# A change to a kernel

A Trainium2 kernel in raw Bass. Each change is traced through the code before it is run; then its result is given, and at the end why.

## The inputs

From the reference program:

~~~python
kernel_name = 'mk_gnn_resnorm_d2_gnn_r32_6c8cea'
~~~

The reference program's inputs, by name, type and shape:

~~~text
x: float32 [3125, 128]
src: int32 [103125]
dst: int32 [103125]
edge_attr_3: float32 [103125, 3]
edge_weight: float32 [103125]
L0_gnn_Wq: float32 [128, 128]
L0_gnn_bq: float32 [128]
L0_gnn_Wk: float32 [128, 128]
L0_gnn_bk: float32 [128]
L0_gnn_Wv: float32 [128, 128]
L0_gnn_bv: float32 [128]
L0_gnn_Wskip: float32 [128, 128]
L0_gnn_bskip: float32 [128]
L0_gnn_Wout: float32 [128, 128]
L0_gnn_bout: float32 [128]
L0_gnn_ln1_w: float32 [128]
L0_gnn_ln1_b: float32 [128]
L0_gnn_W1: float32 [512, 128]
L0_gnn_b1: float32 [512]
L0_gnn_W2: float32 [128, 512]
L0_gnn_b2: float32 [128]
L0_gnn_ln2_w: float32 [128]
L0_gnn_ln2_b: float32 [128]
L1_gnn_W_up0: float32 [32, 32]
L1_gnn_W_up1: float32 [32, 32]
L1_gnn_mlp_w0: float32 [8, 64]
L1_gnn_mlp_b0: float32 [64]
L1_gnn_mlp_w1: float32 [64, 64]
L1_gnn_mlp_b1: float32 [64]
L1_gnn_mlp_w2: float32 [64, 128]
L1_gnn_mlp_b2: float32 [128]
L1_gnn_W_out0: float32 [64, 32]
L1_gnn_W_out1: float32 [64, 32]
~~~

## The kernel

This version passes the check below. Parts that the changes do not touch are left out, as marked.

~~~python
from contextlib import ExitStack
import concourse.bass as bass
from concourse import mybir
import numpy as np
P = 128
F32 = mybir.dt.float32
BF16 = mybir.dt.bfloat16
I32 = mybir.dt.int32
U32 = mybir.dt.uint32
ALU = mybir.AluOpType
ACT = mybir.ActivationFunctionType
AX = mybir.AxisListType
ET = mybir.EngineType
N, E, D, H, C, HID = 3125, 103125, 128, 4, 32, 512
EPS = 1e-5
NB = 8
QT = 4
SLOTS = 4
BODY = QT * SLOTS
ITERS = -(-E // (P * BODY))
NT = ITERS * BODY
TC = -(-NT // P)
TPAD = TC * P
NODE_TILES = -(-(N + P) // P)
NW = NODE_TILES * P
NCH = 7
CW = -(-N // (NCH * 2)) * 2
GE = NT * P // 16
BIG = 1e38
QC = QT * P
assert NCH * CW <= NW and CW <= 512 and NT * P >= E and TPAD >= NT
K_ID, K_IOTA, K_COL, K_NEGB, K_LN, K_EPS = 0, 128, 256, 257, 258, 259
K_N = 260
V_BSKIP, V_BOUT, V_L1W, V_L1B, V_L2W, V_L2B, V_B2, V_B1, V_MB0, V_MB1 = 0, 1, 2, 3, 4, 5, 6, 7, 11, 12
V_N = 13
W_SKIP, W_OUT, W_1, W_2, W_UP, W_M1, W_M2, W_OA, W_OB, W_M0 = 0, 128, 256, 768, 1280, 1408, 1536, 1664, 1792, 1920
W_N = 2048
def build(nc, a, out):
    with ExitStack() as ctx:
        def sb(name, shape, dt=F32):
            return ctx.enter_context(nc.sbuf_tensor(name, shape, dt))
        def sem(name):
            return ctx.enter_context(nc.semaphore(name))
        def slot_sems(name, n=SLOTS):
            return [sem(f"{name}{i}") for i in range(n)]
        def dram(name, shape, dt=F32):
            return nc.dram_tensor(name, shape, dt, kind="Internal").ap()
# ... lines 48 to 56 left out
        weights = sb("weights", [P, W_N])
# ... lines 58 to 63 left out
        rel = sb("rel", [P, NT])
# ... lines 65 to 67 left out
        acc = sb("acc", [P, 2, NW])
# ... lines 69 to 77 left out
        hot = sb("hot", [P, 2, QT, P])
# ... lines 79 to 83 left out
        b2rep = sb("b2rep", [P, QT, D], BF16)
        ones3 = sb("ones3", [P, P], BF16)
        ps = ctx.enter_context(nc.psum_tensor("ps", [P, 8, 512], F32))
        ident = consts[:, K_ID:K_ID + P]
        iota = consts[:, K_IOTA:K_IOTA + P]
        def vec(j, n=1):
            return vecs[:, j:j + n]
        def wt(off, n=P):
            return weights[:, off:off + n]
# ... lines 93 to 110 left out
        R = [arena[:, j * NW:(j + 1) * NW] for j in range(4)]
        hbuf = rows[:].rearrange("p a b c -> p (a b c)")
        MA = arena[:, 0:2 * QC].rearrange("p (b t f) -> p b t f", b=2, t=QT)
        MB = arena[:, 2 * QC:4 * QC].rearrange("p (b t f) -> p b t f", b=2, t=QT)
        h1s = arena[:, 4 * QC:6 * QC].rearrange("p (b n) -> p b n", b=2)
        h2s = arena[:, 6 * QC:8 * QC].rearrange("p (b n) -> p b n", b=2)
        embb = arena[:, 8 * QC:10 * QC].rearrange("p (b n) -> p b n", b=2)
# ... lines 118 to 132 left out
        v_in, exb_ready, hot_ready, msg_ready, sum_ready, acc_step = (
            slot_sems("v_in"), sem("exb_ready"), sem("hot_ready"), sem("msg_ready"), sem("sum_ready"), sem("acc_step"))
# ... lines 135 to 140 left out
        idx2_ready, g_in, e_in = sem("idx2_ready"), slot_sems("g_in"), slot_sems("e_in", 2)
        h1_mm, h1_sb, h2_mm, h2_sb, w_mm = sem("h1_mm"), sem("h1_sb"), sem("h2_mm"), sem("h2_sb"), sem("w_mm")
        hot2_ready, u_ready, vy_ready, t1_ready, t2_ready, w_used, msgs_ready, g_used = (
            sem("hot2_ready"), sem("u_ready"), sem("vy_ready"), sem("t1_ready"), sem("t2_ready"), sem("w_used"), sem("msgs_ready"), sem("g_used"))
        dist_ready = sem("dist_ready")
        sum2_ready, acc2_step, acc2_zero = sem("sum2_ready"), sem("acc2_step"), sem("acc2_zero")
        fin_mm, fin_out = sem("fin_mm"), sem("fin_out")
        def loop(eng, body):
            body(0, True)
            with eng.Fori(1, ITERS) as i:
                body(i, False)
        def node_cols(j):
            return slice(j * CW, (j + 1) * CW)
        dst_flat = a["dst_flat"]
        block = ctx.enter_context(nc.Block())
        @block.sync
        def _(sp):
            sp.dma_start(consts[:], a["consts"]).then_inc(ld["const"], 16)
            sp.dma_start(vecs[:], a["vecs"]).then_inc(ld["const"], 16)
            sp.dma_start(wqkv[:], a["wqkv"]).then_inc(ld["x"], 16)
            sp.dma_start(bqkv[:], a["bqkv"].partition_broadcast(P)).then_inc(ld["x"], 16)
# ... lines 162 to 165 left out
            for g in range(16):
                sp.dma_start(emb[g * NB:(g + 1) * NB, :], a["r_flat"][g * GE:(g + 1) * GE].partition_broadcast(NB)).then_inc(ld["r"], 16)
            sp.dma_start(weights[:], a["weights"]).then_inc(ld["const"], 16)
            sp.dma_start(yvec[:], a["attr_col"]).then_inc(ld["attr"], 16)
            sp.dma_start(b2f[0:1, 0, :], a["mlp_b2"]).then_inc(ld["const"], 16)
# ... lines 171 to 176 left out
            for g in range(16):
                sp.dma_start(emb_rows[:, g * GE:(g + 1) * GE], emb[g * NB:(g + 1) * NB, :]).then_inc(emb_out, 16)
            for b in range(2):
                sp.wait_ge(qkv_out[b], 32 * (NODE_TILES // 2))
# ... lines 181 to 183 left out
            def loads(i, first):
                for s in range(SLOTS):
                    if not first:
                        sp.wait_ge(qe_ready, SLOTS * i + s - SLOTS + 1)
                    _, base = nc.values_load_multi_w_load_instructions(
                        base_i[0:1, bass.ds(i * BODY + s * QT, QT)], engines=(ET.SP,), min_val=0, max_val=N,
                        skip_runtime_bounds_check_because="destinations are node numbers")
                    sp.dma_start(dstb[:, s, :], dst_flat[bass.ds((i * BODY + s * QT) * P, QC)].partition_broadcast(P)).then_inc(a_in[s], 16)
                    for k in range(QT):
                        sp.dma_start(qwin[:, s, k, :], q_tab[bass.ds(base[k], P), :]).then_inc(a_in[s], 16)
# ... lines 194 to 208 left out
            def loads_v(i, first):
                for s in range(SLOTS):
                    if not first:
                        sp.wait_ge(msg_ready, SLOTS * i + s - SLOTS + 1)
                    sp.dma_start(rows[:, s, :, 0:D], v_edges[:, bass.ds((i * BODY + s * QT) * D, QT * D)]
                                 .rearrange("p (t f) -> p t f", t=QT)).then_inc(v_in[s], 16)
# ... lines 215 to 219 left out
            def loads_e(i, first):
                for u in range(2):
                    if not first:
                        sp.wait_ge(h1_mm, 2 * i + u - 1)
                    for half in range(2):
                        sp.dma_start(embb[half * NB:(half + 1) * NB, u, :],
                                     emb_rows[:, bass.ds((i * BODY + (2 * u + half) * QT) * P, QC)]).then_inc(e_in[u], 16)
# ... lines 227 to 231 left out
            sp.wait_ge(fin_out, 16 * NCH)
        def gather_loop(pool, table, width, landed, ready, release):
            limit, zero = pool.alloc_register(f"limit_{width}"), pool.alloc_register(f"zero_{width}")
            pool.reg_mov(limit, N)
            pool.reg_mov(zero, 0)
            def body(i, first):
                for s in range(SLOTS):
                    pool.wait_ge(ready, SLOTS * i + s + 1)
                    if not first:
                        release(i, s)
                    pool.reg_add(limit, limit, zero)
                    for k in range(QT):
                        nc.gpsimd.indirect_dma_start(
                            rows[:, s, k, 0:width], None, table,
                            bass.IndirectOffsetOnAxis(idx[:, s, k:k + 1].bitcast(U32), 0),
                            bounds_check=limit).then_inc(landed[s], 16)
            loop(pool, body)
        @block.gpsimd
        def _(pool):
            for b in range(2):
                pool.wait_ge(qkv_out[b], 32 * (NODE_TILES // 2))
            def release_kv(i, s):
                pool.wait_ge(prod_ready, SLOTS * i + s - SLOTS + 1)
                pool.wait_ge(v_out[s], 16 * i)
            gather_loop(pool, kv_tab, 2 * D, kv_in, idx_ready, release_kv)
            def weighted(i, first):
                for s in range(SLOTS):
                    q = SLOTS * i + s
                    pool.wait_ge(exb_ready, q + 1)
                    pool.wait_ge(v_in[s], 16 * (i + 1))
                    if not first or s >= 2:
                        pool.wait_ge(sum_ready, q - 1)
                    nc.gpsimd.tensor_tensor(msg0[:, s % 2], rows[:, s, :, 0:D], exb[:, s % 2], ALU.mult).then_inc(msg_ready, 1)
            loop(pool, weighted)
            for b in range(2):
                pool.wait_ge(up_out[b], 16 * (NODE_TILES // 2))
            def release_up(i, s):
                pool.wait_ge(g_used, SLOTS * i + s - SLOTS + 1)
            gather_loop(pool, up_tab, D, g_in, idx2_ready, release_up)
        @block.tensor
        def _(pe):
            pe.wait_ge(ld["x"], 48)
            for t in range(NODE_TILES):
                if t >= 2:
                    pe.wait_ge(qkv_sb, t - 1)
                pe.matmul(ps[:, t % 2, 0:3 * D], xT[:, t * P:(t + 1) * P], wqkv[:], start=True, stop=True).then_inc(qkv_mm, 1)
            pe.wait_ge(qkv_sb, NODE_TILES)
            def queries(i, first):
                for s in range(SLOTS):
                    pe.wait_ge(hotT_ready, SLOTS * i + s + 1)
                    if not first:
                        pe.wait_ge(prod_ready, SLOTS * i + s - SLOTS + 1)
                    for k in range(QT):
                        mm = pe.matmul(ps[:, s, k * P:(k + 1) * P], hot[:, s % 2, k, :], qwin[:, s, k, :], start=True, stop=True)
                    mm.then_inc(qe_ready, 1)
            loop(pe, queries)
            pe.wait_ge(ld["const"], 64)
            pe.wait_ge(score_ready, SLOTS * ITERS)
            if TPAD > NT:
                pe.wait_ge(pad_zero, 1)
            for c in range(TC):
                if c >= 4:
                    pe.wait_ge(tr_sb, c - 3)
                for h in range(H):
                    mm = pe.transpose(ps[:, c % 4, h * P:(h + 1) * P], alpha[:, c * P:(c + 1) * P, h], ident)
                mm.then_inc(tr_mm, 1)
            pe.wait_ge(edge_cols, 2)
            pe.transpose(ps[0:2 * H * TC, 4, 0:P], small[:, P:P + 2 * H * TC], ident).then_inc(c_tr, 1)
# ... lines 300 to 303 left out
            for c in range(TC):
                if c >= 4:
                    pe.wait_ge(back_sb, c - 3)
                for h in range(H):
                    mm = pe.transpose(ps[:, c % 4, h * P:(h + 1) * P], sc_t[:, h, c * P:(c + 1) * P], ident)
                mm.then_inc(back_mm, 1)
            pe.wait_ge(back_sb, TC)
            def sums(i, first):
                for s in range(SLOTS):
                    pe.wait_ge(msg_ready, SLOTS * i + s + 1)
                    pe.wait_ge(hot_ready, SLOTS * i + s + 1)
                    if not first or s >= 2:
                        pe.wait_ge(acc_step, QT * (SLOTS * i + s - 1) + 1)
                    for k in range(QT):
                        for m, left in enumerate((msg0, exb)):
                            mm = pe.matmul(ps[:, 2 * (s % 2) + k // 2, (2 * (k % 2) + m) * P:(2 * (k % 2) + m + 1) * P],
                                           left[:, s % 2, k, :], hot[:, s % 2, k, :], start=True, stop=True)
                    mm.then_inc(sum_ready, 1)
            loop(pe, sums)
            def by_chunk(weight, x, wait, done, banks):
                for j in range(NCH):
                    wait(j)
                    pe.matmul(ps[:, banks[j % len(banks)], 0:CW], weight, x[:, node_cols(j)], start=True, stop=True).then_inc(done, 1)
            def skip_wait(j):
                if j == 0:
                    pe.wait_ge(acc_step, QT * SLOTS * ITERS + 1)
                if j >= 2:
                    pe.wait_ge(skip_sb, j - 1)
            by_chunk(wt(W_SKIP), xT, skip_wait, skip_mm, (0, 1))
            def out1_wait(j):
                pe.wait_ge(skip_sb, j + 1)
                if j >= 2:
                    pe.wait_ge(ln_in, j - 1)
            by_chunk(wt(W_OUT), R[0], out1_wait, out1_mm, (2, 3))
            def layer_norm(n):
                for j in range(NCH):
                    g = n * NCH + j
                    pe.wait_ge(ln_in, g + 1)
                    if g >= 2:
                        pe.wait_ge(centred, g - 1)
                    pe.matmul(ps[:, 4 + g % 2, 0:CW], ones_mean[:], R[1][:, node_cols(j)], start=True, stop=True).then_inc(mean_mm, 1)
                for j in range(NCH):
                    g = n * NCH + j
                    pe.wait_ge(squared, g + 1)
                    if g >= 2:
                        pe.wait_ge(std, g - 1)
                    pe.matmul(ps[:, 6 + g % 2, 0:CW], ones_mean[:], R[2][:, node_cols(j)], start=True, stop=True).then_inc(var_mm, 1)
            layer_norm(0)
            for j in range(NCH):
                pe.wait_ge(ln_out, j + 1)
                for m in range(HID // P):
                    n = j * 4 + m
                    if n >= 2:
                        pe.wait_ge(h_sb, n - 1)
                    pe.matmul(ps[:, n % 2, 0:CW], wt(W_1 + m * P), R[1][:, node_cols(j)], start=True, stop=True).then_inc(h_mm, 1)
                pe.wait_ge(h_sb, 4 * (j + 1))
                if j >= 2:
                    pe.wait_ge(ln_in, NCH + j - 1)
                for m in range(HID // P):
                    mm = pe.matmul(ps[:, 2 + j % 2, 0:CW], wt(W_2 + m * P), hbuf[:, ((j % 2) * 4 + m) * CW:((j % 2) * 4 + m + 1) * CW],
                                   start=(m == 0), stop=(m == HID // P - 1))
                mm.then_inc(mlp_mm, 1)
            layer_norm(1)
            layer_norm(2)
            pe.wait_ge(ln_out, 3 * NCH)
            for t in range(NODE_TILES):
                if t >= 2:
                    pe.wait_ge(up_sb, t - 1)
                pe.matmul(ps[:, t % 2, 0:D], xT[:, t * P:(t + 1) * P], wt(W_UP), start=True, stop=True).then_inc(up_mm, 1)
            pe.wait_ge(up_sb, NODE_TILES)
            def sum_quad(i, s, skip_used):
                pe.wait_ge(msgs_ready, SLOTS * i + s + 1)
                pe.wait_ge(hot2_ready, SLOTS * i + s + 1)
                if not skip_used:
                    pe.wait_ge(acc2_step, QT * (SLOTS * i + s - 1) + 1)
                for k in range(QT):
                    for m, left in enumerate((MA, MB)):
                        mm = pe.matmul(ps[:, 4 + 2 * (s % 2) + k // 2, (2 * (k % 2) + m) * P:(2 * (k % 2) + m + 1) * P],
                                       left[:, s % 2, k, :], hot[:, s % 2, k, :], start=True, stop=True)
                mm.then_inc(sum2_ready, 1)
            def mlp_unit(i, first):
                for u in range(2):
                    n = 2 * i + u
                    pe.wait_ge(e_in[u], 32 * (i + 1))
                    if not first or u:
                        pe.wait_ge(h1_sb, n)
                    pe.matmul(ps[:, 0, :], weights[0:2 * NB, W_M0:W_M0 + P], embb[0:2 * NB, u, :], start=True, stop=True).then_inc(h1_mm, 1)
                    pe.wait_ge(h1_sb, n + 1)
                    if not first or u:
                        pe.wait_ge(h2_sb, n)
                    pe.matmul(ps[:, 1, :], wt(W_M1), h1s[:, u, :], start=True, stop=True).then_inc(h2_mm, 1)
                    pe.wait_ge(h2_sb, n + 1)
                    for half in range(2):
                        s = 2 * u + half
                        if not first or s >= 2:
                            pe.wait_ge(w_used, SLOTS * i + s - 1)
                        pe.matmul(ps[:, 2 + s % 2, :], ones3[0:3, :], b2rep[0:3].rearrange("p t f -> p (t f)"),
                                  start=True, stop=False, skip_group_check=True)
                        for k in range(QT):
                            mm = pe.matmul(ps[:, 2 + s % 2, k * P:(k + 1) * P], h2s[64 * half:64 * half + 64, u, k * P:(k + 1) * P],
                                           weights[64 * half:64 * half + 64, W_M2:W_M2 + P], start=False, stop=True, skip_group_check=True)
                        mm.then_inc(w_mm, 1)
                        if not (first and s == 0):
                            sum_quad(i if s else i - 1, (s - 1) % SLOTS, first and s < 3)
            pe.wait_ge(prep, 6)
            loop(pe, mlp_unit)
            sum_quad(ITERS - 1, SLOTS - 1, False)
            for j in range(NCH):
                if j == 0:
                    pe.wait_ge(acc2_step, QT * SLOTS * ITERS + 1)
                if j >= 2:
                    pe.wait_ge(ln_in, 3 * NCH + j - 1)
                pe.matmul(ps[:, j % 2, 0:CW], wt(W_OA), acc[:, 0, node_cols(j)], start=True, stop=False)
                pe.matmul(ps[:, j % 2, 0:CW], wt(W_OB), acc[:, 1, node_cols(j)], start=False, stop=True).then_inc(fin_mm, 1)
            layer_norm(3)
        @block.scalar
        def _(act):
            act.wait_ge(r_clip, 3)
            act.wait_ge(ld["const"], 64)
            nc.scalar.activation(emb, emb, ACT.Square, bias=consts[:, K_NEGB:K_NEGB + 1], scale=float(NB - 1)).then_inc(r_sq, 1)
            act.wait_ge(r_sq, 1)
            nc.scalar.activation(emb, emb, ACT.Exp, bias=consts[:, K_LN:K_LN + 1], scale=-0.5).then_inc(r_exp, 1)
            act.wait_ge(yprep, 3)
            nc.scalar.activation(rel_tmp, rel_tmp, ACT.Sqrt).then_inc(yprep, 1)
            def indices(i, s, ready):
                nc.scalar.copy(idx[:, s, :], src_col[:, bass.ds(i * BODY + s * QT, QT)]).then_inc(ready, 1)
            act.wait_ge(ld["graph"], 48)
            for s in range(SLOTS):
                indices(0, s, idx_ready)
            def store_values(i, first):
                for s in range(SLOTS):
                    act.wait_ge(kv_in[s], 16 * QT * (i + 1))
                    act.dma_start(v_edges[:, bass.ds((i * BODY + s * QT) * D, QT * D)].rearrange("p (t f) -> p t f", t=QT),
                                  rows[:, s, :, D:2 * D]).then_inc(v_out[s], 16)
                    indices(i + 1, s, idx_ready)
# ... lines 439 to 448 left out
                act.wait_ge(back_mm, c + 1)
                nc.scalar.copy(alpha[:, c * P:(c + 1) * P, :].rearrange("p t h -> p h t"),
                               ps[:, c % 4, :].rearrange("p (h e) -> p h e", h=H)).then_inc(back_sb, 1)
            act.wait_ge(back_sb, TC)
            for s in range(SLOTS):
                act.wait_ge(v_out[s], 16 * ITERS)
            def spread(i, first):
                for s in range(SLOTS):
                    if not first or s >= 2:
                        act.wait_ge(sum_ready, SLOTS * i + s - 1)
                    nc.scalar.copy(exb[:, s % 2].rearrange("p t (h c) -> p (t h) c", h=H),
                                   alpha[:, bass.ds(i * BODY + s * QT, QT), :].rearrange("p t h -> p (t h)").unsqueeze(2)
                                   .to_broadcast([P, QT * H, C])).then_inc(exb_ready, 1)
            loop(act, spread)
            def layer_norm(n):
                for j in range(NCH):
                    act.wait_ge(centred, n * NCH + j + 1)
                    nc.scalar.activation(R[2][:, node_cols(j)], R[1][:, node_cols(j)], ACT.Square).then_inc(squared, 1)
                for j in range(NCH):
                    g = n * NCH + j
                    act.wait_ge(var_mm, g + 1)
                    nc.scalar.activation(R[2][:, node_cols(j)], ps[:, 6 + g % 2, 0:CW], ACT.Sqrt,
                                         bias=consts[:, K_EPS:K_EPS + 1]).then_inc(std, 1)
            layer_norm(0)
            for j in range(NCH):
                if j >= 2:
                    act.wait_ge(mlp_mm, j - 1)
                for m in range(HID // P):
                    n = 4 * j + m
                    act.wait_ge(h_mm, n + 1)
                    nc.scalar.activation(hbuf[:, ((j % 2) * 4 + m) * CW:((j % 2) * 4 + m + 1) * CW], ps[:, n % 2, 0:CW], ACT.Relu,
                                         bias=vec(V_B1 + m)).then_inc(h_sb, 1)
            layer_norm(1)
            layer_norm(2)
            for t in range(NODE_TILES):
                act.wait_ge(up_mm, t + 1)
                if t >= 2:
                    act.wait_ge(up_out[t % 2], 16 * (t // 2))
                nc.scalar.mul(work[:, t % 2, 0:D], ps[:, t % 2, 0:D], 1.0 / np.sqrt(32).item()).then_inc(up_sb, 1)
            act.wait_ge(acc2_zero, 2)
            for s in range(SLOTS):
                indices(0, s, idx2_ready)
            def one_hots(i, first, s):
                q = SLOTS * i + s
                if not first or s >= 2:
                    act.wait_ge(sum2_ready, q - 1)
                for k in range(QT):
                    op = nc.scalar.activation(hot[:, s % 2, k, :], iota, ACT.Square,
                                              bias=nrel[:, bass.ds(i * BODY + s * QT + k, 1)])
                op.then_inc(dist_ready, 1)
                act.wait_ge(dist_ready, q + 1)
                nc.scalar.activation(hot[:, s % 2], hot[:, s % 2], ACT.Relu, bias=1.0, scale=-1.0).then_inc(hot2_ready, 1)
            def silus(i, first):
                for u in range(2):
                    n = 2 * i + u
                    act.wait_ge(h1_mm, n + 1)
                    nc.scalar.activation(h1s[:, u, :], ps[:, 0, :], ACT.Silu, bias=vec(V_MB0)).then_inc(h1_sb, 1)
                    act.wait_ge(h2_mm, n + 1)
                    if not first:
                        act.wait_ge(w_mm, 2 * n - 2)
                    nc.scalar.activation(h2s[:, u, :], ps[:, 1, :], ACT.Silu, bias=vec(V_MB1)).then_inc(h2_sb, 1)
                    for s in (2 * u, 2 * u + 1):
                        act.wait_ge(g_in[s], 16 * QT * (i + 1))
                        indices(i + 1, s, idx2_ready)
                        one_hots(i, first, s)
            loop(act, silus)
            layer_norm(3)
        @block.vector
        def _(dve):
            v = nc.vector
            yv = yvec[:].rearrange("p (t c) -> p t c", c=3)
            sq3 = acc[:, 1, 0:3 * NT].rearrange("p (t c) -> p t c", c=3)
            dve.wait_ge(ld["x"], 48)
            for t in range(NODE_TILES):
                dve.wait_ge(qkv_mm, t + 1)
                if t >= 2:
                    dve.wait_ge(qkv_out[t % 2], 32 * (t // 2))
                v.tensor_tensor(work[:, t % 2, 0:3 * D], ps[:, t % 2, 0:3 * D], bqkv[:], ALU.add).then_inc(qkv_sb, 1)
            dve.wait_ge(ld["graph"], 48)
            dve.wait_ge(ld["const"], 64)
            v.tensor_tensor(rel[:], dst_i[:], base_i[:], ALU.subtract).then_inc(prep, 1)
            v.tensor_scalar(win[:], base_i[:], consts[:, K_COL:K_COL + 1], None, ALU.add).then_inc(prep, 1)
            v.memset(ones_mean[:], 1.0 / D).then_inc(prep, 1)
            v.memset(ones3[:], 1.0).then_inc(prep, 1)
            dve.wait_ge(ld["r"], 16 * 16)
            v.tensor_scalar(emb_m, emb, 1.0, 1e4, ALU.is_gt, ALU.mult).then_inc(r_clip, 1)
            dve.wait_ge(r_clip, 1)
            v.tensor_scalar(emb, emb, 0.0, 1.0, ALU.max, ALU.min).then_inc(r_clip, 1)
            dve.wait_ge(r_clip, 2)
            v.tensor_tensor(emb, emb, emb_m, ALU.add).then_inc(r_clip, 1)
            dve.wait_ge(ld["attr"], 16)
            v.tensor_tensor(sq3, yv, yv, ALU.mult).then_inc(yprep, 1)
            dve.wait_ge(yprep, 1)
            v.tensor_reduce(rel_tmp, sq3, AX.X, ALU.add).then_inc(yprep, 2)
            dve.wait_ge(yprep, 4)
            v.tensor_scalar(rel_tmp, rel_tmp, 1e-12, None, ALU.add).then_inc(yprep, 1)
            dve.wait_ge(yprep, 5)
            v.reciprocal(rel_tmp, rel_tmp).then_inc(yprep, 1)
# ... lines 547 to 566 left out
            def product(i, s, first):
                q = SLOTS * i + s
                dve.wait_ge(qe_ready, q + 1)
                dve.wait_ge(kv_in[s], 16 * QT * (i + 1))
                if not first:
                    dve.wait_ge(score_ready, q - 1)
                v.tensor_tensor(work[:, s % 2, :].rearrange("p (t f) -> p t f", t=QT),
                                ps[:, s, :].rearrange("p (t f) -> p t f", t=QT), rows[:, s, :, 0:D], ALU.mult).then_inc(prod_ready, 1)
                dve.wait_ge(prod_ready, q + 1)
                v.tensor_reduce(alpha[:, bass.ds(i * BODY + s * QT, QT), :].rearrange("p t h -> p (t h)"),
                                work[:, s % 2, :].rearrange("p (g c) -> p g c", c=C), AX.X, ALU.add).then_inc(score_ready, 1)
            def scores(i, first):
                for s in range(SLOTS):
                    q = SLOTS * i + s
                    dve.wait_ge(a_in[s], 16 * (1 + QT) * (i + 1))
                    if not first or s >= 2:
                        dve.wait_ge(qe_ready, q - 1)
                    v.tensor_tensor(hot[:, s % 2], dstb[:, s, :].rearrange("p (t e) -> p t e", t=QT),
                                    win[:, bass.ds(i * BODY + s * QT, QT)].unsqueeze(2).to_broadcast([P, QT, P]),
                                    ALU.is_equal).then_inc(hotT_ready, 1)
                    if not (first and s == 0):
                        product(i if s else i - 1, (s - 1) % SLOTS, first and s < 3)
# ... lines 589 to 614 left out
            K = H * TC
# ... lines 616 to 620 left out
            for s in range(SLOTS):
                dve.wait_ge(v_out[s], 16 * ITERS)
            for k in range(2):
                v.tensor_tensor(rowmask[:, k, :], rowi[:, 2 * k, :], rowi[:, 2 * k + 1, :], ALU.is_equal).then_inc(mask_ready, 1)
            dve.wait_ge(mask_ready, 11)
            v.tensor_scalar(rowmask, rowmask, 0.5, 2 * BIG, ALU.subtract, ALU.mult).then_inc(mask_ready, 1)
# ... lines 627 to 642 left out
                for h in range(H):
                    dve.wait_ge(mx, n + H)
                    v.tensor_tensor(tot_t[:, h, :], tot_t[:, h, :], fw_t[:, h, :], ALU.max).then_inc(mx, 1)
                    n += 1
                n += H
                dve.wait_ge(mx, n)
            for h in range(H):
                v.tensor_tensor(sc_t[:, h, :], sc_t[:, h, :], tot_t[:, h, :], ALU.subtract).then_inc(shifted, 1)
            dve.wait_ge(back_sb, TC)
            def add_quad(i, s, bank0, ready, step):
                q = SLOTS * i + s
                dve.wait_ge(ready, q + 1)
                _, base = nc.values_load_multi_w_load_instructions(
                    base_i[0:1, bass.ds(i * BODY + s * QT, QT)], engines=(ET.DVE,), min_val=0, max_val=N,
                    skip_runtime_bounds_check_because="destinations are node numbers")
                for k in range(QT):
                    dve.wait_ge(step, QT * q + k + 1)
                    to = acc[:, :, bass.ds(base[k], P)]
                    op = v.tensor_tensor(to, to, ps[:, bank0 + 2 * (s % 2) + k // 2, (k % 2) * 256:(k % 2) * 256 + 256]
                                         .rearrange("p (m f) -> p m f", m=2), ALU.add)
                    op.then_inc(step, 1)
            v.memset(acc[:], 0.0).then_inc(acc_zero, 1)
            v.memset(flag[:], 0.0).then_inc(acc_step, 1)
            dve.wait_ge(acc_zero, 1)
            dve.wait_ge(acc_step, 1)
            def sum_edges(i, first):
                for s in range(SLOTS):
                    q = SLOTS * i + s
                    if not first or s >= 2:
                        dve.wait_ge(sum_ready, q - 1)
                    v.tensor_tensor(hot[:, s % 2], iota.unsqueeze(1).to_broadcast([P, QT, P]),
                                    rel[:, bass.ds(i * BODY + s * QT, QT)].unsqueeze(2).to_broadcast([P, QT, P]),
                                    ALU.is_equal).then_inc(hot_ready, 1)
                    if not (first and s == 0):
                        add_quad(i if s else i - 1, (s - 1) % SLOTS, 0, sum_ready, acc_step)
            loop(dve, sum_edges)
            add_quad(ITERS - 1, SLOTS - 1, 0, sum_ready, acc_step)
            dve.wait_ge(acc_step, QT * SLOTS * ITERS + 1)
            for j in range(NCH):
                cs = node_cols(j)
                v.tensor_scalar(R[3][:, cs], acc[:, 1, cs], 1e-30, None, ALU.max).then_inc(conv_a, 1)
            for j in range(NCH):
                cs = node_cols(j)
                dve.wait_ge(conv_a, j + 1)
                v.reciprocal(R[2][:, cs], R[3][:, cs]).then_inc(conv_b, 1)
                dve.wait_ge(conv_b, j + 1)
                v.tensor_tensor(R[0][:, cs], acc[:, 0, cs], R[2][:, cs], ALU.mult).then_inc(conv, 1)
            for j in range(NCH):
                cs = node_cols(j)
                dve.wait_ge(conv, j + 1)
                dve.wait_ge(skip_mm, j + 1)
                v.scalar_tensor_tensor(out=R[0][:, cs], in0=ps[:, j % 2, 0:CW], scalar=vec(V_BSKIP), in1=R[0][:, cs],
                                       op0=ALU.add, op1=ALU.add).then_inc(skip_sb, 1)
            for j in range(NCH):
                cs = node_cols(j)
                dve.wait_ge(out1_mm, j + 1)
                v.scalar_tensor_tensor(out=R[1][:, cs], in0=ps[:, 2 + j % 2, 0:CW], scalar=vec(V_BOUT), in1=xT[:, cs],
                                       op0=ALU.add, op1=ALU.add).then_inc(ln_in, 1)
            def layer_norm(n, affine=None):
                for j in range(NCH):
                    g, cs = n * NCH + j, node_cols(j)
                    dve.wait_ge(mean_mm, g + 1)
                    v.tensor_tensor(R[1][:, cs], R[1][:, cs], ps[:, 4 + g % 2, 0:CW], ALU.subtract).then_inc(centred, 1)
                for j in range(NCH):
                    g, cs = n * NCH + j, node_cols(j)
                    dve.wait_ge(std, g + 1)
                    v.reciprocal(R[2][:, cs], R[2][:, cs]).then_inc(inv, 1)
                    dve.wait_ge(inv, g + 1)
                    op = v.tensor_tensor(R[1][:, cs], R[1][:, cs], R[2][:, cs], ALU.mult)
                    if affine is None:
                        op.then_inc(ln_out, 1)
                    else:
                        op.then_inc(scaled, 1)
                        dve.wait_ge(scaled, g + 1)
                        v.tensor_scalar(R[1][:, cs], R[1][:, cs], vec(affine), vec(affine + 1), ALU.mult, ALU.add).then_inc(ln_out, 1)
            layer_norm(0, V_L1W)
            for j in range(NCH):
                cs = node_cols(j)
                dve.wait_ge(mlp_mm, j + 1)
                v.scalar_tensor_tensor(out=R[1][:, cs], in0=ps[:, 2 + j % 2, 0:CW], scalar=vec(V_B2), in1=R[1][:, cs],
                                       op0=ALU.add, op1=ALU.add).then_inc(ln_in, 1)
            layer_norm(1, V_L2W)
            for j in range(NCH):
                cs = node_cols(j)
                dve.wait_ge(ln_out, NCH + j + 1)
                v.tensor_tensor(R[1][:, cs], R[1][:, cs], xT[:, cs], ALU.add).then_inc(ln_in, 1)
            v.memset(acc[:], 0.0).then_inc(acc2_zero, 1)
            for j in range(NCH):
                g, cs = 2 * NCH + j, node_cols(j)
                dve.wait_ge(mean_mm, g + 1)
                v.tensor_tensor(R[1][:, cs], R[1][:, cs], ps[:, 4 + g % 2, 0:CW], ALU.subtract).then_inc(centred, 1)
            for j in range(NCH):
# ... lines 735 to 738 left out
                v.tensor_tensor(xT[:, cs], R[1][:, cs], R[2][:, cs], ALU.mult).then_inc(ln_out, 1)
            v.tensor_scalar(nrel, rel[:], -1.0, None, ALU.mult).then_inc(acc2_zero, 1)
            dve.wait_ge(b2_in, 48)
            v.tensor_copy(b2rep[0:3], b2rows[0:3].unsqueeze(1).to_broadcast([3, QT, D])).then_inc(prep, 1)
            v.memset(flag[:, 1:2], 0.0).then_inc(acc2_step, 1)
            dve.wait_ge(acc2_zero, 2)
            dve.wait_ge(acc2_step, 1)
            dve.wait_ge(ln_out, 3 * NCH)
            def messages(i, first):
                for s in range(SLOTS):
                    q = SLOTS * i + s
                    b = s % 2
                    if not first or s >= 2:
                        dve.wait_ge(sum2_ready, q - 1)
                    g = rows[:, s, :, 0:D]
                    w = ps[:, 2 + b, :].rearrange("p (t f) -> p t f", t=QT)
                    ss = g[:, :, 0:32]
                    vv = g[:, :, 32:128].rearrange("p t (c m) -> p t c m", c=3)
                    y = yvec[:, bass.ds((i * BODY + s * QT) * 3, 3 * QT)].rearrange("p (t c) -> p t c", c=3) \
                        .unsqueeze(3).to_broadcast([P, QT, 3, 32])
                    vyb = vy[:, b].rearrange("p t (c m) -> p t c m", c=3)
                    dve.wait_ge(g_in[s], 16 * QT * (i + 1))
                    v.tensor_tensor(vyb, vv, y, ALU.mult).then_inc(vy_ready, 1)
                    dve.wait_ge(w_mm, q + 1)
                    v.tensor_tensor(ub[:, b], w[:, :, 32:64], ss, ALU.mult).then_inc(u_ready, 1)
                    dve.wait_ge(vy_ready, q + 1)
                    v.tensor_tensor(tb[:, 2 * b], vyb[:, :, 0], vyb[:, :, 1], ALU.add).then_inc(t1_ready, 1)
                    v.tensor_tensor(MA[:, b, :, 0:32], w[:, :, 0:32], ss, ALU.mult)
                    dve.wait_ge(t1_ready, q + 1)
                    v.tensor_tensor(tb[:, 2 * b + 1], tb[:, 2 * b], vyb[:, :, 2], ALU.add).then_inc(t2_ready, 1)
                    v.tensor_tensor(MB[:, b, :, 32:128].rearrange("p t (c m) -> p t c m", c=3),
                                    w[:, :, 64:96].unsqueeze(2).to_broadcast([P, QT, 3, 32]), vv, ALU.mult).then_inc(g_used, 1)
                    dve.wait_ge(t2_ready, q + 1)
                    v.tensor_tensor(MB[:, b, :, 0:32], w[:, :, 96:128], tb[:, 2 * b + 1], ALU.mult).then_inc(w_used, 1)
                    dve.wait_ge(u_ready, q + 1)
                    v.tensor_tensor(MA[:, b, :, 32:128].rearrange("p t (c m) -> p t c m", c=3),
                                    ub[:, b].unsqueeze(2).to_broadcast([P, QT, 3, 32]), y, ALU.mult).then_inc(msgs_ready, 1)
                    if not (first and s == 0):
                        add_quad(i if s else i - 1, (s - 1) % SLOTS, 4, sum2_ready, acc2_step)
            loop(dve, messages)
            add_quad(ITERS - 1, SLOTS - 1, 4, sum2_ready, acc2_step)
            for j in range(NCH):
                cs = node_cols(j)
                dve.wait_ge(fin_mm, j + 1)
                v.scalar_tensor_tensor(out=R[1][:, cs], in0=ps[:, j % 2, 0:CW], scalar=1.0 / (8.0 * 16.0), in1=xT[:, cs],
                                       op0=ALU.mult, op1=ALU.add).then_inc(ln_in, 1)
            layer_norm(3)
_SHAPES = {
    "consts": (P, K_N), "vecs": (P, V_N), "weights": (P, W_N), "wqkv": (P, 3 * D), "bqkv": (3 * D,), "xT": (P, NW),
    "src_col": (P, NT + BODY), "dst_col": (P, NT), "dst_first": (NT,), "dst_flat": (TPAD * P,), "neighbours": (P, 2 * TC),
# ... lines 789 to 792 left out
    def l0(n):
        return f["L0_gnn_" + n]
    def l1(n):
        return f["L1_gnn_" + n]
# ... lines 797 to 843 left out
    first, last = tiles[:, 0], tiles[:, -1]
    before = np.concatenate([[-1], last[:-1]]).astype(np.int32)
    after = np.concatenate([first[1:], [-1]]).astype(np.int32)
# ... lines 847 to 856 left out
def kernel(**inputs):
# ... lines 858 to 862 left out
    for k, shape in _SHAPES.items():
        assert arrays[k].shape == shape, (k, arrays[k].shape, shape)
        aps[k] = nc.dram_tensor("in_" + k, shape, mybir.dt.from_np(arrays[k].dtype), kind="ExternalInput").ap()
    out = nc.dram_tensor("out_t", (D, N), F32, kind="ExternalOutput").ap()
# ... lines 867 to 870 left out
~~~

## The check

Each version is built for the chip and then run in the instruction-level simulator with its race detector on. The run must end, and the outputs must be finite and agree with the reference within bounds. A version can fail by a data race, a semaphore race, a deadlock, NaN or inf, wrong values, a read of memory that it has not written, or a refusal by the build. The simulator fills memory that was never written with NaN and refuses most reads of bytes that still belong to an earlier tile.

## Change 1, to the kernel above

~~~diff
--- before.py
+++ after.py
@@ -149,6 +149,11 @@
             body(0, True)
             with eng.Fori(1, ITERS) as i:
                 body(i, False)
+        def loop_ahead(eng, body):
+            body(0, True, False)
+            with eng.Fori(1, ITERS - 1) as i:
+                body(i, False, False)
+            body(ITERS - 1, False, True)
         def node_cols(j):
             return slice(j * CW, (j + 1) * CW)
         dst_flat = a["dst_flat"]
@@ -260,7 +265,7 @@
                     pool.wait_ge(exb_ready, q + 1)
                     pool.wait_ge(v_in[s], 16 * (i + 1))
                     if not first or s >= 2:
-                        pool.wait_ge(sum_ready, q - 1)
+                        pool.wait_ge(sum_ready, QT * (q - 1))
                     nc.gpsimd.tensor_tensor(msg0[:, s % 2], rows[:, s, :, 0:D], exb[:, s % 2], ALU.mult).then_inc(msg_ready, 1)
             loop(pool, weighted)
             for b in range(2):
@@ -318,7 +323,7 @@
                         for m, left in enumerate((msg0, exb)):
                             mm = pe.matmul(ps[:, 2 * (s % 2) + k // 2, (2 * (k % 2) + m) * P:(2 * (k % 2) + m + 1) * P],
                                            left[:, s % 2, k, :], hot[:, s % 2, k, :], start=True, stop=True)
-                    mm.then_inc(sum_ready, 1)
+                        mm.then_inc(sum_ready, 1)
             loop(pe, sums)
             def by_chunk(weight, x, wait, done, banks):
                 for j in range(NCH):
@@ -371,42 +376,54 @@
                     pe.wait_ge(up_sb, t - 1)
                 pe.matmul(ps[:, t % 2, 0:D], xT[:, t * P:(t + 1) * P], wt(W_UP), start=True, stop=True).then_inc(up_mm, 1)
             pe.wait_ge(up_sb, NODE_TILES)
-            def sum_quad(i, s, skip_used):
+            def hidden1(i, u, n):
+                pe.wait_ge(e_in[u], 32 * (i + 1))
+                if not (isinstance(n, int) and n == 0):
+                    pe.wait_ge(h1_sb, n)
+                pe.matmul(ps[:, 0, :], weights[0:2 * NB, W_M0:W_M0 + P], embb[0:2 * NB, u, :], start=True, stop=True).then_inc(h1_mm, 1)
+            def hidden2(u, n):
+                pe.wait_ge(h1_sb, n + 1)
+                if not (isinstance(n, int) and n == 0):
+                    pe.wait_ge(h2_sb, n)
+                pe.matmul(ps[:, 1, :], wt(W_M1), h1s[:, u, :], start=True, stop=True).then_inc(h2_mm, 1)
+            def edge_weights(i, first, s):
+                pe.wait_ge(h2_sb, 2 * i + s // 2 + 1)
+                if not first or s >= 2:
+                    pe.wait_ge(w_used, SLOTS * i + s - 1)
+                half, u = s % 2, s // 2
+                pe.matmul(ps[:, 2 + s % 2, :], ones3[0:3, :], b2rep[0:3].rearrange("p t f -> p (t f)"),
+                          start=True, stop=False, skip_group_check=True)
+                for k in range(QT):
+                    mm = pe.matmul(ps[:, 2 + s % 2, k * P:(k + 1) * P], h2s[64 * half:64 * half + 64, u, k * P:(k + 1) * P],
+                                   weights[64 * half:64 * half + 64, W_M2:W_M2 + P], start=False, stop=True, skip_group_check=True)
+                mm.then_inc(w_mm, 1)
+            def sum_quad(i, s, first):
                 pe.wait_ge(msgs_ready, SLOTS * i + s + 1)
                 pe.wait_ge(hot2_ready, SLOTS * i + s + 1)
-                if not skip_used:
+                if not (first and s < 2):
                     pe.wait_ge(acc2_step, QT * (SLOTS * i + s - 1) + 1)
                 for k in range(QT):
                     for m, left in enumerate((MA, MB)):
                         mm = pe.matmul(ps[:, 4 + 2 * (s % 2) + k // 2, (2 * (k % 2) + m) * P:(2 * (k % 2) + m + 1) * P],
                                        left[:, s % 2, k, :], hot[:, s % 2, k, :], start=True, stop=True)
-                mm.then_inc(sum2_ready, 1)
-            def mlp_unit(i, first):
+                    mm.then_inc(sum2_ready, 1)
+            def edge_units(i, first, last):
                 for u in range(2):
                     n = 2 * i + u
-                    pe.wait_ge(e_in[u], 32 * (i + 1))
-                    if not first or u:
-                        pe.wait_ge(h1_sb, n)
-                    pe.matmul(ps[:, 0, :], weights[0:2 * NB, W_M0:W_M0 + P], embb[0:2 * NB, u, :], start=True, stop=True).then_inc(h1_mm, 1)
-                    pe.wait_ge(h1_sb, n + 1)
-                    if not first or u:
-                        pe.wait_ge(h2_sb, n)
-                    pe.matmul(ps[:, 1, :], wt(W_M1), h1s[:, u, :], start=True, stop=True).then_inc(h2_mm, 1)
-                    pe.wait_ge(h2_sb, n + 1)
-                    for half in range(2):
-                        s = 2 * u + half
-                        if not first or s >= 2:
-                            pe.wait_ge(w_used, SLOTS * i + s - 1)
-                        pe.matmul(ps[:, 2 + s % 2, :], ones3[0:3, :], b2rep[0:3].rearrange("p t f -> p (t f)"),
-                                  start=True, stop=False, skip_group_check=True)
-                        for k in range(QT):
-                            mm = pe.matmul(ps[:, 2 + s % 2, k * P:(k + 1) * P], h2s[64 * half:64 * half + 64, u, k * P:(k + 1) * P],
-                                           weights[64 * half:64 * half + 64, W_M2:W_M2 + P], start=False, stop=True, skip_group_check=True)
-                        mm.then_inc(w_mm, 1)
-                        if not (first and s == 0):
-                            sum_quad(i if s else i - 1, (s - 1) % SLOTS, first and s < 3)
+                    ahead = not (last and u == 1)
+                    if ahead:
+                        hidden1(i + u, 1 - u, n + 1)
+                    edge_weights(i, first, 2 * u)
+                    if not (first and u == 0):
+                        sum_quad(i if u else i - 1, (2 * u - 1) % SLOTS, first)
+                    if ahead:
+                        hidden2(1 - u, n + 1)
+                    edge_weights(i, first, 2 * u + 1)
+                    sum_quad(i, 2 * u, first)
             pe.wait_ge(prep, 6)
-            loop(pe, mlp_unit)
+            hidden1(0, 0, 0)
+            hidden2(0, 0)
+            loop_ahead(pe, edge_units)
             sum_quad(ITERS - 1, SLOTS - 1, False)
             for j in range(NCH):
                 if j == 0:
@@ -455,7 +472,7 @@
             def spread(i, first):
                 for s in range(SLOTS):
                     if not first or s >= 2:
-                        act.wait_ge(sum_ready, SLOTS * i + s - 1)
+                        act.wait_ge(sum_ready, QT * (SLOTS * i + s - 1))
                     nc.scalar.copy(exb[:, s % 2].rearrange("p t (h c) -> p (t h) c", h=H),
                                    alpha[:, bass.ds(i * BODY + s * QT, QT), :].rearrange("p t h -> p (t h)").unsqueeze(2)
                                    .to_broadcast([P, QT * H, C])).then_inc(exb_ready, 1)
@@ -491,27 +508,38 @@
             def one_hots(i, first, s):
                 q = SLOTS * i + s
                 if not first or s >= 2:
-                    act.wait_ge(sum2_ready, q - 1)
+                    act.wait_ge(sum2_ready, QT * (q - 1))
                 for k in range(QT):
                     op = nc.scalar.activation(hot[:, s % 2, k, :], iota, ACT.Square,
                                               bias=nrel[:, bass.ds(i * BODY + s * QT + k, 1)])
                 op.then_inc(dist_ready, 1)
                 act.wait_ge(dist_ready, q + 1)
                 nc.scalar.activation(hot[:, s % 2], hot[:, s % 2], ACT.Relu, bias=1.0, scale=-1.0).then_inc(hot2_ready, 1)
-            def silus(i, first):
+            def silu1(u, n):
+                act.wait_ge(h1_mm, n + 1)
+                if not (isinstance(n, int) and n < 2):
+                    act.wait_ge(h2_mm, n - 1)
+                nc.scalar.activation(h1s[:, u, :], ps[:, 0, :], ACT.Silu, bias=vec(V_MB0)).then_inc(h1_sb, 1)
+            def silu2(u, n):
+                act.wait_ge(h2_mm, n + 1)
+                if not (isinstance(n, int) and n < 2):
+                    act.wait_ge(w_mm, 2 * n - 2)
+                nc.scalar.activation(h2s[:, u, :], ps[:, 1, :], ACT.Silu, bias=vec(V_MB1)).then_inc(h2_sb, 1)
+            def edge_units(i, first, last):
                 for u in range(2):
                     n = 2 * i + u
-                    act.wait_ge(h1_mm, n + 1)
-                    nc.scalar.activation(h1s[:, u, :], ps[:, 0, :], ACT.Silu, bias=vec(V_MB0)).then_inc(h1_sb, 1)
-                    act.wait_ge(h2_mm, n + 1)
-                    if not first:
-                        act.wait_ge(w_mm, 2 * n - 2)
-                    nc.scalar.activation(h2s[:, u, :], ps[:, 1, :], ACT.Silu, bias=vec(V_MB1)).then_inc(h2_sb, 1)
-                    for s in (2 * u, 2 * u + 1):
-                        act.wait_ge(g_in[s], 16 * QT * (i + 1))
-                        indices(i + 1, s, idx2_ready)
+                    ahead = not (last and u == 1)
+                    for half, silu in enumerate((silu1, silu2)):
+                        s = 2 * u + half
+                        if ahead:
+                            silu(1 - u, n + 1)
                         one_hots(i, first, s)
-            loop(act, silus)
+                        if not last:
+                            act.wait_ge(g_in[s], 16 * QT * (i + 1))
+                            indices(i + 1, s, idx2_ready)
+            silu1(0, 0)
+            silu2(0, 0)
+            loop_ahead(act, edge_units)
             layer_norm(3)
         @block.vector
         def _(dve):
@@ -649,18 +677,19 @@
             for h in range(H):
                 v.tensor_tensor(sc_t[:, h, :], sc_t[:, h, :], tot_t[:, h, :], ALU.subtract).then_inc(shifted, 1)
             dve.wait_ge(back_sb, TC)
-            def add_quad(i, s, bank0, ready, step):
-                q = SLOTS * i + s
-                dve.wait_ge(ready, q + 1)
+            def bases(i, s):
                 _, base = nc.values_load_multi_w_load_instructions(
                     base_i[0:1, bass.ds(i * BODY + s * QT, QT)], engines=(ET.DVE,), min_val=0, max_val=N,
                     skip_runtime_bounds_check_because="destinations are node numbers")
-                for k in range(QT):
-                    dve.wait_ge(step, QT * q + k + 1)
-                    to = acc[:, :, bass.ds(base[k], P)]
-                    op = v.tensor_tensor(to, to, ps[:, bank0 + 2 * (s % 2) + k // 2, (k % 2) * 256:(k % 2) * 256 + 256]
-                                         .rearrange("p (m f) -> p m f", m=2), ALU.add)
-                    op.then_inc(step, 1)
+                return base
+            def add_tile(i, s, k, base, bank0, ready, step):
+                t = QT * (SLOTS * i + s) + k
+                if k % 2 == 0:
+                    dve.wait_ge(ready, t + 2)
+                dve.wait_ge(step, t + 1)
+                to = acc[:, :, bass.ds(base[k], P)]
+                v.tensor_tensor(to, to, ps[:, bank0 + 2 * (s % 2) + k // 2, (k % 2) * 256:(k % 2) * 256 + 256]
+                                .rearrange("p (m f) -> p m f", m=2), ALU.add).then_inc(step, 1)
             v.memset(acc[:], 0.0).then_inc(acc_zero, 1)
             v.memset(flag[:], 0.0).then_inc(acc_step, 1)
             dve.wait_ge(acc_zero, 1)
@@ -668,15 +697,21 @@
             def sum_edges(i, first):
                 for s in range(SLOTS):
                     q = SLOTS * i + s
+                    before = None if first and s == 0 else (i if s else i - 1, (s - 1) % SLOTS)
+                    if before:
+                        base = bases(*before)
                     if not first or s >= 2:
-                        dve.wait_ge(sum_ready, q - 1)
-                    v.tensor_tensor(hot[:, s % 2], iota.unsqueeze(1).to_broadcast([P, QT, P]),
-                                    rel[:, bass.ds(i * BODY + s * QT, QT)].unsqueeze(2).to_broadcast([P, QT, P]),
-                                    ALU.is_equal).then_inc(hot_ready, 1)
-                    if not (first and s == 0):
-                        add_quad(i if s else i - 1, (s - 1) % SLOTS, 0, sum_ready, acc_step)
+                        dve.wait_ge(sum_ready, QT * (q - 1))
+                    for k in range(QT):
+                        op = v.tensor_scalar(hot[:, s % 2, k, :], iota, rel[:, bass.ds(i * BODY + s * QT + k, 1)], None, ALU.is_equal)
+                        if k == QT - 1:
+                            op.then_inc(hot_ready, 1)
+                        if before:
+                            add_tile(*before, k, base, 0, sum_ready, acc_step)
             loop(dve, sum_edges)
-            add_quad(ITERS - 1, SLOTS - 1, 0, sum_ready, acc_step)
+            base = bases(ITERS - 1, SLOTS - 1)
+            for k in range(QT):
+                add_tile(ITERS - 1, SLOTS - 1, k, base, 0, sum_ready, acc_step)
             dve.wait_ge(acc_step, QT * SLOTS * ITERS + 1)
             for j in range(NCH):
                 cs = node_cols(j)
@@ -748,8 +783,12 @@
                 for s in range(SLOTS):
                     q = SLOTS * i + s
                     b = s % 2
-                    if not first or s >= 2:
-                        dve.wait_ge(sum2_ready, q - 1)
+                    before = None if first and s == 0 else (i if s else i - 1, (s - 1) % SLOTS)
+                    if before:
+                        base = bases(*before)
+                    def add(k):
+                        if before:
+                            add_tile(*before, k, base, 4, sum2_ready, acc2_step)
                     g = rows[:, s, :, 0:D]
                     w = ps[:, 2 + b, :].rearrange("p (t f) -> p t f", t=QT)
                     ss = g[:, :, 0:32]
@@ -763,20 +802,26 @@
                     v.tensor_tensor(ub[:, b], w[:, :, 32:64], ss, ALU.mult).then_inc(u_ready, 1)
                     dve.wait_ge(vy_ready, q + 1)
                     v.tensor_tensor(tb[:, 2 * b], vyb[:, :, 0], vyb[:, :, 1], ALU.add).then_inc(t1_ready, 1)
+                    add(0)
+                    if not first or s >= 2:
+                        dve.wait_ge(sum2_ready, QT * (q - 1))
                     v.tensor_tensor(MA[:, b, :, 0:32], w[:, :, 0:32], ss, ALU.mult)
                     dve.wait_ge(t1_ready, q + 1)
                     v.tensor_tensor(tb[:, 2 * b + 1], tb[:, 2 * b], vyb[:, :, 2], ALU.add).then_inc(t2_ready, 1)
+                    add(1)
                     v.tensor_tensor(MB[:, b, :, 32:128].rearrange("p t (c m) -> p t c m", c=3),
                                     w[:, :, 64:96].unsqueeze(2).to_broadcast([P, QT, 3, 32]), vv, ALU.mult).then_inc(g_used, 1)
+                    add(2)
                     dve.wait_ge(t2_ready, q + 1)
                     v.tensor_tensor(MB[:, b, :, 0:32], w[:, :, 96:128], tb[:, 2 * b + 1], ALU.mult).then_inc(w_used, 1)
                     dve.wait_ge(u_ready, q + 1)
                     v.tensor_tensor(MA[:, b, :, 32:128].rearrange("p t (c m) -> p t c m", c=3),
                                     ub[:, b].unsqueeze(2).to_broadcast([P, QT, 3, 32]), y, ALU.mult).then_inc(msgs_ready, 1)
-                    if not (first and s == 0):
-                        add_quad(i if s else i - 1, (s - 1) % SLOTS, 4, sum2_ready, acc2_step)
+                    add(3)
             loop(dve, messages)
-            add_quad(ITERS - 1, SLOTS - 1, 4, sum2_ready, acc2_step)
+            base = bases(ITERS - 1, SLOTS - 1)
+            for k in range(QT):
+                add_tile(ITERS - 1, SLOTS - 1, k, base, 4, sum2_ready, acc2_step)
             for j in range(NCH):
                 cs = node_cols(j)
                 dve.wait_ge(fin_mm, j + 1)
~~~

### Trace

1. Hunks in order.
 - `loop_ahead`: first and last trips peeled, `Fori(1, ITERS - 1)` between.
 - Pool `weighted`: wait becomes `QT * (q - 1)` on `sum_ready`.
 - PE `sums`: `sum_ready` rises once per `k`.
 - PE edge phase: `hidden1`, `hidden2`, `edge_weights`, `sum_quad`, `edge_units`; banks 0, 1, 2-3 and 4-7; `sum2_ready` per `k`.
 - ACT `spread`, `one_hots`: waits scaled. `silu1`, `silu2` run one unit ahead; `indices` skipped on the last trip.
 - DVE: `add_quad` split into `bases` and `add_tile`; `sum_edges` builds `hot` per `k` by `tensor_scalar`; `messages` interleaves the adds and moves the `sum2_ready` wait.

2. Constants: 103125 / 2048 rounds up to `ITERS` = 51. PE and ACT run trip 0, trips 1 to 49, and trip 50. The other engines keep 0, then 1 to 50. The totals agree: 204 quads, 816 counts on `sum_ready` and on `sum2_ready`, and 817 on each step semaphore with its initial 1.

3. Is every printed `sum_ready` user rescaled? Quad q reuses a slot last read by quad q-2, whose fourth increment is 4(q-1). Pool, ACT and DVE all wait `QT * (q - 1)`: q=2 gives 4, q=100 gives 396, q=203 gives 808. `add_tile` waits `t + 2` at even k: quad 0 waits 2, then 4. No printed consumer keeps the old scale. Some SP lines are left out, so the verdict rests on the printed ones.

4. Can DVE read a PSUM bank that PE still writes? Tiles k=0,1 share one bank and k=2,3 the next. At k=0, count 4q+2 means both tiles of the first bank have completed; k=1 needs nothing more. At k=2, count 4q+4 covers the second bank. PE then goes to quad q+1 in the opposite pair. Returning for q+2 it waits for step `4(q+1)+1`, which covers all adds of quad q. The PSUM page of the Trainium skill demands separation by bank and quadrant, and these counts give it.

5. Does `sum_edges` publish `hot` too early? Only k=3 carries `hot_ready`, and the four writes precede that increment on one queue. The Trainium skill's PSUM page gives VectorE a strict FIFO queue, and the last write carries the completion increment. The slot was freed by the `QT * (q - 1)` wait before k=0. The operands are fp32 SBUF `iota` and a `[P, 1]` pointer scalar from `rel`, which the VectorE page permits; `rel` was computed before `sc_t` work. A dynamically placed bias column is already used on ACT; the column here has the same shape.

6. Can interleaving the adds block `hot_ready`? For q=1, hot k=0 is followed by a wait for `sum_ready` 2. PE quad 0 needs `hot_ready` 1 and `msg_ready` 1, neither from quad 1. At q=2 the adds of quad 1 need its sums, which need `hot_ready` 2, given at q=1 k=3. At q=203 the same relation holds, and the final loop adds quad 203. Each accumulation waits for step `t + 1`, so overlapping windows in `acc` remain ordered.

7. Edge hidden layers. PE issues h1(0); ACT answers h1_sb 1; h2(0) follows; ACT answers h2_sb 1. In trip 0, u=0, PE issues h1(1), weights 0, h2(1), weights 1, sum 0. u=1 issues h1(2), weights 2, sum 1, h2(2), weights 3, sum 2. Middle trip i=20,u=1 has n=41: `hidden1(21, 0, 42)` waits e_in[0] 704 and h1_sb 42. SP supplies trip 21 after h1_mm 41, which is earlier. Trip 50,u=1 skips both ahead calls, and its 102 units are complete.

8. Are the look-ahead buffers free? Bank 0 for n waits h1_sb n; bank 1 waits h2_sb n. `silu1` n=2 waits h2_mm 1 before replacing h1s[0]. `silu2` n=2 waits w_mm 2, meaning both quads of unit 0 have read h2s[0]. For n=101 these are 100 and 200. The `isinstance` guards skip only n=0 on PE and n<2 on ACT; expressions and trip 50's integers take the waits.

9. Does ACT order against PE order form a cycle? ACT trip 0: silu1(1), hots 0, silu2(1), hots 1, silu1(2), hots 2, silu2(2), hots 3. Hots 2 needs sum2 4, which is quad 0, before h1(2) on PE. PE's h2(2) follows sum 1, which needs hots 1, already issued. Hots 3 needs sum 1 (8). In trip 1, silu1(3) waits h1_mm 4, after sum 2 on PE; of ACT's hots, sum 2 needs hots 2. Hots 4 needs sum 2, and silu2(3) follows sum 3, which needs hots 3. Each dependence points backward.

10. ACT also waits g_in after a hot. For q=0 the gather needs idx2_ready 1, given before the loop. Slot 0 of trip 1 needs idx2_ready 5 and g_used 1; both come from trip 0. ACT rewrites `idx[:, s, :]` only after that slot's gathers landed. Trip 50 omits unused indices, and DVE itself waits for g_in 3264 there.

11. DVE versus PE: quad 1 waits w_mm 2, then `add(0)` waits sum2_ready 2. PE issues weights 1 before sum 0. Quad 2 waits w_mm 3; weights 2 precedes sum 1 on PE and needs w_used 1. Weights 3 needs w_used 2, from DVE quad 1. Sum 2 waits acc2_step 5, which DVE finishes in quad 1. At quad 4, weights 4 precedes sum 3. The pattern repeats without a cycle.

12. Did moving the old `sum2_ready` wait expose `vy`, `ub` or `tb`? MA and MB writes still follow it. `vy` slot 0 at quad 2 follows t2_ready 1. `ub` slot 0 was last read by the quad-0 msgs_ready operation; quad 1's `add(0)` waited on a PE sum that waited for it. `tb` reads precede that too. Reads of `w` all end at `w_used`, and reads of `g` at `g_used`, as the added add tiles touch neither.

13. PE sum coverage: trip i sums 4i-1, 4i, 4i+1, 4i+2; the final call sums 203. The first two skip `acc2_step`, quad 2 waits 5. The bias matmul still opens each bank 2/3 group and the four weight matmuls follow without a foreign matmul in that bank. MA, MB and `hot` are read before their count-based release.

14. The riskiest new access is the early read of a half-filled sum quad. `if k % 2 == 0: dve.wait_ge(ready, t + 2)` closes it by whole banks. The unit-ahead rewrites are closed by h2_mm `n - 1` and w_mm `2 * n - 2`. No printed fault remains; residual risk lies in builder handling of the added dynamic scalars and the left-out lines. The forecast is a pass.

Verdict before the run: it passes the check (chance of passing: 86 in 100).

### Result

The version passed the check.

## Why change 1 passed

A near version failed with a data race:

~~~text
PsumBankConflict: PSUM bank conflict (core 0): DVE READ(ps) and the earlier PE WRITE(ps) both use PSUM bank 0, partitions 0-31, and nothing orders them: the earlier instruction is PE instruction #904 and engine DVE is only synchronized with PE instructions through #902.
Prior Instruction I-1082 :  PE Matmult out=[dt.float32@ps_set+384:[[4096, 128], [1, 128]]] in=[dt.float32@hot_set+128:[[1024, 128], [1, 128]], dt.float32@arena_set+128:[[13312, 128], [1, 128]]] start_tensor_calc=True stop_tensor_calc=True tile_size=(128, 128) tile_position=(0, 0)  update:S[sum_ready]++1
[cut]
~~~

From that version to this one:

~~~diff
--- before.py
+++ after.py
@@ -685,5 +685,6 @@
             def add_tile(i, s, k, base, bank0, ready, step):
                 t = QT * (SLOTS * i + s) + k
-                dve.wait_ge(ready, t + 1)
+                if k % 2 == 0:
+                    dve.wait_ge(ready, t + 2)
                 dve.wait_ge(step, t + 1)
                 to = acc[:, :, bass.ds(base[k], P)]
~~~

`sums` now raises `sum_ready` after each tile `k`, two matmuls apiece, but tiles k=0 and k=1 share one PSUM bank (`2 * (s % 2) + k // 2`), as do k=2 and k=3. A DVE read released per tile would meet PE still writing the other half. `if k % 2 == 0: dve.wait_ge(ready, t + 2)` prevents this: quad 0 waits for 2, then 4, so both tiles of a bank are complete before its first read. PE returns to that bank only after `acc_step` reaches `QT * (SLOTS * i + s - 1) + 1`.

The near version had `dve.wait_ge(ready, t + 1)`. Its message names a PE write at `ps_set+384` with `hot_set+128`, which is k=1, m=1 in bank 0. DVE was synchronized through PE #902, and the write is #904, two matmuls later: exactly tile k=1. The columns are disjoint, but the bank is shared.

The old kernel was protected by one increment per quad and `dve.wait_ge(ready, q + 1)`. The deciding rule, separation by bank and quadrant, is in the message and on the skill's PSUM page, which reports a collision error and mostly wrong read data on trn2. `sum2_ready` uses the same `add_tile` at bank 4; a near failure there was not run.

The trace in hindsight. Step 4 decided it: "count 4q+2 means both tiles of the first bank have completed". The counts hold on recounting: 204 quads, 816 increments per sum semaphore, 817 per step semaphore, 704 on `e_in[0]`, 3264 on `g_in`. Step 3 kept to printed users of `sum_ready`, with some SP lines left out; step 14 left builder handling of the dynamic scalars as a doubt. The pass settles both for this check. It shows nothing about a chip, which was not run.

To carry over. When a completion semaphore is split from per-group to per-tile increments, check that each wait covers every write to the PSUM bank being read, since disjoint columns of one bank and quadrant still conflict.
